# A change to a kernel

A Trainium2 kernel in raw Bass. Each change is traced through the code before it is run; then its result is given, and at the end why.

## The inputs

From the reference program:

~~~python
kernel_name = 'mk_gnn_resnorm_d2_gnn_r8_b2e21c'
~~~

The reference program's inputs, by name, type and shape:

~~~text
x: float32 [12500, 128]
src: int32 [212500]
dst: int32 [212500]
edge_type_8: int32 [212500]
edge_weight: float32 [212500]
L0_gnn_W_msg: float32 [128, 128]
L0_gnn_b_msg: float32 [128]
L0_gnn_W_out: float32 [128, 128]
L0_gnn_b_out: float32 [128]
L1_gnn_w1: float32 [8, 128, 128]
L1_gnn_sl1: float32 [128, 128]
L1_gnn_b1: float32 [128]
L1_gnn_w2: float32 [8, 128, 128]
L1_gnn_sl2: float32 [128, 128]
L1_gnn_b2: float32 [128]
~~~

## The kernel

This version passes the check below. Parts that the changes do not touch are left out, as marked.

~~~python
from contextlib import ExitStack
import concourse.bass as bass
from concourse import mybir
P = 128
F32 = mybir.dt.float32
I32 = mybir.dt.int32
ALU = mybir.AluOpType
ACT = mybir.ActivationFunctionType
AX = mybir.AxisListType.X
UNROLL = 4
RING = 2 * UNROLL
TPG = 8
HALF = TPG // 2
GROUP = TPG * P
ROWS = 104
NO_NODE = float(1 << 20)
ROW = 1079
HALVES = 2
LAG_TRIM = 2
FETCHES = 2
EIGHT = 8
MOST = 80
LN_EPS = 1e-5
class Block:
    def __init__(self, b, first, u, ring=UNROLL, late=0):
        self.b = b
        self.n = b + first
        self.u = u % ring
        self.late = late
class At:
    def __init__(self, s, u):
        self.s = s
        self.u = u
        self.static = isinstance(s, int)
    def block(self, behind, count, first=0):
        if self.static and not 0 <= self.s + self.u - behind < count:
            return None
        return Block(self.s + (self.u - behind), first, self.u - behind)
    def group(self, q, per_step, count, first=0):
        g = self.s * per_step + (self.u * per_step + q)
        if self.static and not 0 <= g < count:
            return None
        return Block(g, first, self.u * per_step + q, RING, 1)
def pipeline(eng, emit, steps, full):
    lo = -(-(full[0] + UNROLL) // UNROLL)
    hi = max(full[1] // UNROLL, lo)
    for s in range(lo * UNROLL):
        emit(At(s - s % UNROLL, s % UNROLL))
    if hi > lo:
        with eng.Fori(lo, hi) as i:
            for u in range(UNROLL):
                emit(At(i * UNROLL, u))
    for s in range(hi * UNROLL, steps):
        emit(At(s - s % UNROLL, s % UNROLL))
def need(eng, sem, value):
    if isinstance(value, int) and value <= 0:
        return
    eng.wait_ge(sem, value)
def build(nc, x, src, dst, edge_type, edge_weight, W_msg, b_msg, W_out, b_out,
          w1, sl1, b1, w2, sl2, b2, out):
    N, D = x.shape
    E = src.shape[0]
    R = w1.shape[0]
    assert D == P
    BLOCKS = -(-N // P)
    NP = BLOCKS * P
    TAIL = N - (BLOCKS - 1) * P
    GROUPS = -(-(-(-E // GROUP)) // RING) * RING
    EXTRA = -(-BLOCKS // RING) * RING
    SLOTS = -(-(GROUPS + EXTRA) // ROWS) * ROWS
    CHUNKS = SLOTS // ROWS
    assert GROUPS == 2 * ROWS and UNROLL % 2 == 0
    LAG = -(-(GROUPS // 2 * P - N) // P) + 1
    PAIR = RING // UNROLL
    TRIMMED = -(-E // ROW)
    SIDE = -(-TRIMMED // HALVES)
    FULL = E // ROW
    COUNT = (GROUPS, TRIMMED, TRIMMED)
    FIRST = (0, GROUPS, GROUPS + TRIMMED)
    LAGS = (LAG, LAG_TRIM, LAG_TRIM)
    RD = R * D
    H = RD // 2
    ctx = ExitStack()
    with ctx:
        def sb(name, shape, dt=F32):
            return ctx.enter_context(nc.sbuf_tensor(name, shape, dt))
        def sem(name):
            return ctx.enter_context(nc.semaphore(name))
        def ring_sems(name, n):
            return [sem(f"{name}{i}") for i in range(n)]
        msg_table = nc.dram_tensor("msg_table", (N, D), F32, kind="Internal").ap()
        rel_tables = [nc.dram_tensor(f"rel_table{i}", (NP * R, D), F32, kind="Internal").ap()
                      for i in range(2)]
        x1_dram = nc.dram_tensor("x1_dram", (NP, D), F32, kind="Internal").ap()
        kind_line = nc.dram_tensor("kind_line", (NP + P,), F32, kind="Internal").ap()
# ... lines 96 to 112 left out
        br = [sb(f"br{i}", [P, 1]) for i in range(2)]
# ... lines 114 to 129 left out
        raws = [[a.bitcast(I32) for a in parts_of[0:3]] + [parts_of[3]],
                [spare[:, k, :].bitcast(I32) for k in range(3)] + [spare[:, 3, :]]]
# ... lines 132 to 158 left out
        before = sb("before", [P, P])
        quads = rows[0:ROWS, 0:RING // 2, :, :].rearrange("p u t (n f) -> p (u t n) f", f=4)
        sorted_dram = nc.dram_tensor("sorted_edges", (SLOTS * GROUP, 4), F32,
# ... lines 162 to 167 left out
        bank = [ctx.enter_context(nc.psum_tensor(f"bank{i}", [P, 512], F32)) for i in range(8)]
# ... lines 169 to 177 left out
        s_const = sem("s_const")
        s_w = sem("s_w")
        s_raw = [ring_sems(f"s_raw{c}", 4) for c in range(2)]
        class LayoutSems:
            def __init__(self, name):
                if name == "lay":
                    self.clear = sem(f"{name}_clear")
                self.dve = sem(f"{name}_dve")
                self.flt = sem(f"{name}_flt")
                self.tr = sem(f"{name}_tr")
                self.te = sem(f"{name}_te")
                self.low = sem(f"{name}_low")
                self.cnt = sem(f"{name}_cnt")
                self.flag = sem(f"{name}_flag")
        lay, lay2 = LayoutSems("lay"), LayoutSems("lay2")
# ... lines 193 to 203 left out
        class NodeSems:
            def __init__(self, name, ln=False, table=False):
                if ln or not table or name == "msg":
                    self.xin = ring_sems(f"{name}_xin", UNROLL)
# ... lines 208 to 242 left out
            def __init__(self, name):
                self.index = sem(f"{name}_index")
                self.rows = [ring_sems(f"{name}_rows{k}", 2) for k in range(RING)]
                self.hot = sem(f"{name}_hot")
                self.scaled = sem(f"{name}_scaled")
                self.ready = sem(f"{name}_ready")
                self.prod = sem(f"{name}_prod")
                self.added = sem(f"{name}_added")
# ... lines 251 to 269 left out
        IN_ORDER = 2
        LOADS = [1, 3]
        BATCHES = 8
        def load_edges(eng, c):
            if c:
                eng.wait_ge(lay.clear, 1)
            for k, a in enumerate((src, dst, edge_type, edge_weight)):
                left = min(E - c * ROWS * GROUP, ROWS * GROUP)
                full, part = divmod(left, GROUP)
                at, done = c * ROWS * GROUP, 0
                for m in ([full] if full == ROWS else [full // 16 * 16, full % 16]):
                    eng.dma_start(raws[c][k][done:done + m, :],
                                  a[at:at + m * GROUP].rearrange("(p n) -> p n", p=m)
                                  ).then_inc(s_raw[c][k], 16)
                    at, done = at + m * GROUP, done + m
                if part:
                    eng.dma_start(raws[c][k][done:done + 1, 0:part],
                                  a[at:at + part].rearrange("(p n) -> p n", p=1)
                                  ).then_inc(s_raw[c][k], 16)
        def load_sorted(eng):
            for c in range(CHUNKS):
                need(eng, lay2.tr, BATCHES * c)
                eng.dma_start(quads, sorted_dram[c * ROWS * GROUP:(c + 1) * ROWS * GROUP, :]
                              .rearrange("(p n) f -> p n f", p=ROWS)).then_inc(s_quads, 16)
        def dve_layout(sems, chunks, sorted_edges):
            link = [0]
            def linked(ins):
                ins.then_inc(sems.dve, 1)
                link[0] += 1
                nc.vector.wait_ge(sems.dve, link[0])
            if not sorted_edges:
                for k, empty in enumerate((0, int(NO_NODE), 0, 0)):
                    ins = nc.vector.memset(raws[1][k][96:ROWS, :], empty)
                ins.then_inc(sems.clear, 1)
            f_src, f_rel, f_place = (a[0:ROWS, :] for a in flt)
            for c in range(chunks):
                if sorted_edges:
                    e_src, e_dst, e_type = (quads[:, :, f] for f in range(3))
                    nc.vector.wait_ge(s_quads, 16 * (c + 1))
                else:
                    e_src, e_dst, e_type = (raws[c][f][0:ROWS, :] for f in range(3))
                    nc.vector.wait_ge(s_raw[c][0], 16 * LOADS[c])
                need(nc.vector, sems.tr, BATCHES * c - 6)
                nc.vector.tensor_copy(f_src, e_src).then_inc(sems.flt, 1)
                if not sorted_edges:
                    nc.vector.tensor_copy(ids[0][0:ROWS, c, :], e_src[:, GROUP - P:GROUP])
                if not sorted_edges:
                    nc.vector.wait_ge(s_raw[c][1], 16 * LOADS[c])
                linked(nc.vector.tensor_reduce(out=low[:, c:c + 1], in_=e_dst, axis=AX,
                                               op=ALU.min))
                linked(nc.vector.tensor_scalar(low[:, c:c + 1], low[:, c:c + 1], float(N), None,
                                               ALU.min))
                need(nc.vector, sems.tr, BATCHES * c - 4)
                linked(nc.vector.tensor_scalar(f_place, e_dst, low[:, c:c + 1], None,
                                               ALU.subtract))
                need(nc.vector, sems.tr, BATCHES * c - 2)
                if not sorted_edges:
                    linked(nc.vector.tensor_scalar(f_rel, f_place, float(P), None, ALU.is_ge))
                    linked(nc.vector.tensor_reduce(out=beyond[:, c:c + 1], in_=f_rel, axis=AX,
# ... lines 329 to 335 left out
            ins = nc.vector.tensor_copy(base_row[0:1, 0:chunks * ROWS],
                                        bank[0][0:1, 0:chunks * ROWS])
            if not sorted_edges:
                nc.vector.wait_ge(sems.cnt, 1)
                ins = nc.vector.tensor_scalar(fault[0:1, 0:1], bank[1][0:1, 0:1],
                                              float(E - GROUPS * GROUP), None, ALU.add)
            ins.then_inc(sems.flag, 1)
        def pe_layout(sems, chunks, sorted_edges):
            batch = 0
            for c in range(chunks):
                e_weight = quads[:, :, 3] if sorted_edges else raws[c][3][0:ROWS, :]
                links = 3 if sorted_edges else 6
                for k, a in enumerate((flt[0][0:ROWS, :], flt[2][0:ROWS, :], flt[1][0:ROWS, :],
                                       e_weight)):
                    if k == 1:
                        nc.tensor.wait_ge(sems.dve, links * c + 3)
                    elif k < 3:
                        nc.tensor.wait_ge(sems.flt, 2 * c + (1 if k == 0 else 2))
                    elif not sorted_edges:
                        nc.tensor.wait_ge(s_raw[c][3], 16 * LOADS[c])
                    for h in range(2):
                        need(nc.tensor, sems.te, batch - 7)
                        for j in range(HALF):
                            t = h * HALF + j
                            ins = nc.tensor.transpose(bank[batch % 8][:, j * ROWS:(j + 1) * ROWS],
                                                      a[:, t * P:(t + 1) * P],
                                                      ident[0:ROWS, 0:ROWS])
# ... lines 363 to 365 left out
            for c in range(chunks):
                ins = nc.tensor.matmul(bank[0][0:1, c * ROWS:(c + 1) * ROWS], low[:, c:c + 1],
                                       ident[0:ROWS, 0:ROWS], start=True, stop=True)
            ins.then_inc(sems.low, 1)
# ... lines 370 to 389 left out
        EP = max(d for d in range(1, P + 1) if E % d == 0)
        TILES = E // EP
        PARTS = -(-TILES // GROUP)
        while TILES % PARTS:
            PARTS += 1
        PT = TILES // PARTS
# ... lines 396 to 411 left out
        def dve_sort():
            v = nc.vector
            links = [0]
            def linked(ins):
                ins.then_inc(s_link, 1)
                links[0] += 1
                v.wait_ge(s_link, links[0])
            v.wait_ge(lay.te, BATCHES * IN_ORDER)
            v.wait_ge(s_drained, 1)
            linked(v.memset(quads, 0.0))
            v.memset(quads[:, :, 1:2], NO_NODE).then_inc(s_blank, 1)
            linked(v.memset(fill[:, :], 0.0))
            for n in range(2 * PARTS):
# ... lines 425 to 448 left out
                    def then(ins):
                        ins.then_inc(s_link, 1)
                        step[0] += 1
                        v.wait_ge(s_link, t * each + (first + step[0]))
# ... lines 453 to 506 left out
        def pass_waits(eng, sem):
            eng.sem_inc(sem, 1)
        def rows_in(st):
            return TAIL if isinstance(st.b, int) and st.b == BLOCKS - 1 else P
        def span(st, n=P):
            if isinstance(st.b, int):
                return slice(st.b * P, st.b * P + n)
            return bass.ds(st.b * P, n)
        def loaded(st):
            return (st.n - st.u + UNROLL) * (16 // UNROLL)
        IDX_LEAD = 3
        EARLY = RING
        def group_cols(a, st, lead):
            return a[:, at_index(st.b + lead), :]
        def at_index(b, size=1):
            return slice(b, b + size) if isinstance(b, int) else bass.ds(b, size)
        def gathered(st, h):
            full = (st.n - st.u + RING * (1 + st.late)) * (16 * HALF // RING)
            if st.late or h == 0:
                return full
            return full - 16 * sum(n <= st.n and n % RING == st.u
                                   for a in (by_sync, by_act) for n in a.uses)
# ... lines 529 to 541 left out
        def act_ready(layer, sems, st):
            other, m = fetched_by(layer, st)
            nc.scalar.wait_ge(sems.hot, st.n + 1)
            for h in range(2):
                if layer == 0:
                    nc.scalar.wait_ge(sems.scaled, st.n * 2 + (h + 1))
                    own = h and other is not None
                    if own:
                        nc.scalar.activation(other.tile(m), other.tile(m), ACT.Relu)
# ... lines 551 to 583 left out
        def early_gathers():
            nc.gpsimd.wait_ge(lay.te, 2)
            for g in range(EARLY):
                if g == RING // 2:
                    nc.gpsimd.wait_ge(lay.te, BATCHES * IN_ORDER)
                    nc.gpsimd.wait_ge(lay.flag, 1)
                static_gather(0, g)
        def pe_convert(g):
# ... lines 592 to 608 left out
        def act_convert(g):
            for h in range(2):
                i = 2 * g + h
                nc.scalar.wait_ge(s_turned, i + 1)
                need(nc.scalar, s_product, i - 1)
                nc.scalar.activation(sheet_feat[:, h, :], ps_t[h][:, :], ACT.Copy
                                     ).then_inc(s_feat, 1)
        class Fetch:
# ... lines 617 to 633 left out
            def number(self, layer, g):
                return self.base[layer] + self.groups[layer].index(g)
            def tile(self, m):
                return extra[self.name][:, m % FETCHES, :]
            def wait(self, eng, m):
                eng.wait_ge(s_fetched[self.name][m % FETCHES], 16 * P * (m // FETCHES + 1))
            def eight(self, eng, layer, step, k):
# ... lines 641 to 649 left out
                if part == 0:
# ... lines 651 to 654 left out
                    else:
                        eng.wait_ge(lay.flag, 1)
                table = rel_tables[layer - 1] if layer else msg_table
                _, at = nc.values_load_multi_w_load_instructions(
# ... lines 659 to 661 left out
                for j in range(EIGHT):
                    row = part * EIGHT + j
                    eng.dma_start(self.tile(m)[row:row + 1, :], table[bass.ds(at[j], 1), :]
# ... lines 665 to 667 left out
        def fetched_by(layer, st):
            if not st.late:
                for a in (by_sync, by_act):
                    if st.b in a.groups[layer]:
                        return a, a.number(layer, st.b)
            return None, 0
        def dve_group(layer, sems, st, lead, spots=place):
# ... lines 675 to 682 left out
            if layer == 0:
# ... lines 684 to 686 left out
                for h in range(2):
# ... lines 688 to 691 left out
                    for j in range(HALF):
# ... lines 693 to 695 left out
                        if other is not None and t == TPG - 1:
                            other.wait(nc.vector, m)
                            tile = other.tile(m)
# ... lines 699 to 703 left out
        def dve_add(sems, st, lead, bases=base_row):
            k = st.u % 2
            base = nc.vector.value_load(bases[0:1, at_index(st.b + lead)], min_val=0,
                                        max_val=N)
            nc.vector.wait_ge(sems.prod, st.n + 1)
            need(nc.vector, sems.added, st.n)
            window = agg[:, bass.ds(base, P)]
            nc.vector.tensor_tensor(out=window, in0=window, in1=ps_edge[k][:, 0:P],
                                    op=ALU.add).then_inc(sems.added, 1)
        def pe_group(layer, sems, st):
            k = st.u % 2
            other, m = fetched_by(layer, st)
            for h in range(2):
                nc.tensor.wait_ge(sems.ready, st.n * 2 + (h + 1))
                for j in range(HALF):
                    t = h * HALF + j
                    tile = rows[:, st.u, t, :]
                    if other is not None and t == TPG - 1:
                        tile = other.tile(m)
# ... lines 723 to 725 left out
        def edge_step(eng, layer, sems, at, groups, lead, first):
            steps = groups // PAIR
            if eng is nc.scalar:
                if at.static and at.s + at.u == 0:
                    for s in range(IDX_LEAD):
                        act_index(layer, sems, Block(s, first // PAIR, s), lead, first)
                ahead = at.block(-IDX_LEAD, steps, first // PAIR)
                if ahead is not None:
                    act_index(layer, sems, ahead, lead, first)
            for q in range(PAIR):
                st = at.group(q, PAIR, groups, first)
                if eng is nc.vector:
# ... lines 738 to 740 left out
                    if last is not None:
                        dve_add(sems, last, lead)
                elif st is not None:
                    if eng is nc.scalar:
                        act_ready(layer, sems, st)
                    elif eng is nc.gpsimd:
                        pool_gather(layer, sems, st, at.block(0, steps, first // PAIR))
                    elif eng is nc.tensor:
                        pe_group(layer, sems, st)
        def edge_loop(eng, layer, sems, groups, lead, first):
            steps = groups // PAIR
            pipeline(eng, lambda at: edge_step(eng, layer, sems, at, groups, lead, first),
                     steps + (eng is nc.vector), (1, steps - IDX_LEAD))
        QUAD = 4
        SHEET = QUAD * P
        SHEETS = -(-N // SHEET)
        CUT = (N - (SHEETS - 1) * SHEET) // QUAD
        assert N % QUAD == 0
        sheet_in = tab[:, :, 0:QUAD * D]
        sheet_out = tab[:, :, QUAD * D:2 * QUAD * D]
        sheet_feat = raws[0][0].bitcast(F32).rearrange("p (k n) -> p k n", k=2)
        ZERO = -(-(NP + P) // SHEETS)
        def parts(st):
            return CUT if isinstance(st.b, int) and st.b == SHEETS - 1 else P
        def move_sheet(eng, st, slot, dram, load, semaphores):
            r = parts(st)
            runs = [(0, r)] if r % 16 == 0 else [(0, r // 16 * 16), (r // 16 * 16, r)]
            for n, (p0, p1) in enumerate(runs):
                if p0 == p1:
                    continue
                far = dram[at_index(st.b * SHEET + p0 * QUAD, (p1 - p0) * QUAD), :].rearrange(
                    "(p u) d -> p (u d)", u=QUAD)
                side = slot[p0:p1, st.u, :]
                to, of = (side, far) if load else (far, side)
                eng.dma_start(to, of).then_inc(semaphores[st.u] if n == 0 else s_cut, 16)
        def load_sheet(eng, st):
            need(eng, msg_sems.xuse, st.n - UNROLL + 1)
            move_sheet(eng, st, sheet_in, x, True, msg_sems.xin)
        def message_table(eng):
            s = msg_sems
            def emit(at):
                st = at.block(0, SHEETS)
                if eng is nc.sync and st is not None:
                    eng.wait_ge(s.tabd, st.n + 1)
                    move_sheet(eng, st, sheet_out, msg_table, False, s.tst)
                    ahead = at.block(-UNROLL, SHEETS)
                    if ahead is not None:
                        load_sheet(eng, ahead)
                if eng is nc.tensor and st is not None:
                    r = parts(st)
                    eng.wait_ge(s.xin[st.u], loaded(st))
                    if r % 16:
                        eng.wait_ge(s_cut, 16)
                    need(eng, s.feat, st.n - 1)
                    for u in range(QUAD):
                        ins = eng.transpose(ps_t[st.u % 2][:, u * P:u * P + r],
                                            sheet_in[0:r, st.u, u * D:(u + 1) * D],
                                            ident[0:r, 0:r])
                    ins.then_inc(s.xuse, 1)
                if eng is nc.scalar and st is not None:
                    eng.wait_ge(s.xuse, st.n + 1)
                    need(eng, s.prod, st.n - 1)
                    w = slice(0, parts(st))
                    to, of = (a.rearrange("p (u n) -> p u n", u=QUAD)[:, :, w]
                              for a in (sheet_feat[:, st.u % 2, :], ps_t[st.u % 2][:, :]))
                    eng.activation(to, of, ACT.Copy).then_inc(s.feat, 1)
                    piece = agg[:, st.b * ZERO:min((st.b + 1) * ZERO, NP + P)]
                    eng.activation(piece, ones[:, 0:1].to_broadcast([P, piece.shape[1]]), ACT.Copy,
                                   scale=0.0).then_inc(s_zero, 1)
                if eng is nc.vector and st is not None:
                    r = parts(st)
                    eng.wait_ge(s.prod, st.n + 1)
                    need(eng, s.tst[st.u], loaded(st) - 16)
                    eng.tensor_copy(sheet_out[0:r, st.u, :], ps_sheet[st.u % 2][0:r, :]
                                    ).then_inc(s.tabd, 1)
                    dve_fit(st.b - FIT_FROM)
                st = at.block(1, SHEETS)
                if eng is nc.tensor and st is not None:
                    r = parts(st)
                    eng.wait_ge(s.feat, st.n + 1)
                    need(eng, s.tabd, st.n - 1)
                    for u in range(QUAD):
                        ins = eng.matmul(ps_sheet[st.u % 2][0:r, u * D:(u + 1) * D],
                                         sheet_feat[:, st.u % 2, u * P:u * P + r], wm[:, :],
                                         start=True, stop=True)
                    ins.then_inc(s.prod, 1)
                    if st.b == FIT_FROM + FIT_BEATS * HALVES + 1:
                        pe_fit()
            for n in range(SHEETS + (eng is nc.tensor)):
                emit(At(n - n % UNROLL, n % UNROLL))
        PRODUCTS = (3, 0)
        LAST_STAGE = (4, 1, 2)
        LAST_TRIM = (6, 3, 2)
        LOAD_AHEAD = 2
        def batch_end(st):
            return st.u == UNROLL - 1 or (isinstance(st.b, int) and st.b == BLOCKS - 1)
        def short_batch(st):
            return batch_end(st) and st.u < UNROLL - 1
        def batch(st):
            size = (st.u + 1) * P
            if isinstance(st.b, int):
                return slice((st.b - st.u) * P, (st.b - st.u) * P + size)
            return bass.ds((st.b - st.u) * P, size)
        def table_free(eng, sems, st, trim):
            need(eng, sems.taba, st.n)
            need(eng, sems.tabd, st.n)
            if trim:
                need(eng, sems.pick, PICKS * st.n - 1)
            if st.u == 0:
                need(eng, sems.own, st.n)
            if batch_end(st) and not (trim and short_batch(st)):
                need(eng, sems.agg, st.n - st.u)
        def act_start(layer, sems, st):
            nc.scalar.activation(agg[:, batch(st)], ps_self[:, 0:(st.u + 1) * P],
                                 ACT.Identity, bias=br[layer][:, :]
                                 ).then_inc(sems.agg, st.u + 1)
# ... lines 857 to 896 left out
        def pe_own(layer, sems, st, trim):
            own = feat[:, 0:st.u + 1, :].rearrange("p u n -> p (u n)")
            nc.tensor.matmul(ps_self[:, 0:(st.u + 1) * P], ws[layer][:, :], own, start=True,
                             stop=not trim).then_inc(sems.own, st.u + 1)
# ... lines 901 to 939 left out
        PICKS = 4
        OWN_ROWS = 6
        def own_row_of(b, r=P):
            k = b % OWN_ROWS
            return own_row[0:r, k * D:(k + 1) * D]
# ... lines 945 to 960 left out
        def dve_own_row(sems, st):
            need(nc.vector, sems.joined, st.n - OWN_ROWS + 1)
            nc.vector.wait_ge(sems.pick, PICKS * st.n + 3)
            nc.vector.tensor_reduce(out=own_row_of(st.b),
                                    in_=picked[:, :].rearrange("p (r e) -> p e r", r=R), axis=AX,
                                    op=ALU.add).then_inc(sems.pick, 1)
        def dve_nodes(layer, stage, trim):
            sems = node_sems[layer]
            st = stage(PRODUCTS[layer] + 1) if layer < 2 else None
            if st is not None:
                nc.vector.wait_ge(sems.prod, st.n + 1)
                need(nc.vector, sems.tst[st.u], loaded(st) - 16)
                nc.vector.tensor_copy(tab[:, st.u, 0:H], ps_tab[0][:, :]).then_inc(sems.tabd, 1)
                if trim:
                    dve_pick(layer, sems, st)
# ... lines 976 to 1010 left out
        def sync_nodes(layer, stage, trim):
# ... lines 1012 to 1019 left out
            if st is not None:
                nc.sync.wait_ge(sems.tabd, st.n + 1)
                nc.sync.wait_ge(sems.taba, st.n + 1)
                table = rel_tables[layer].rearrange("(n r) d -> n (r d)", r=R)
                nc.sync.dma_start(table[span(st), :], tab[:, st.u, :]).then_inc(sems.tst[st.u], 16)
            st = stage(2) if layer != 1 else None
            if st is not None:
                nc.sync.wait_ge(sems.norm, st.n + 1)
                r = P if layer == 0 else rows_in(st)
                to = x1_dram if layer == 0 else out
                nc.sync.dma_start(to[span(st, r), :], normed[0:r, st.u, :]
                                  ).then_inc(sems.nst[st.u], 16)
        def node_step(eng, layer, at, lag, trim=False):
            run = {nc.scalar: act_nodes, nc.tensor: pe_nodes, nc.vector: dve_nodes,
                   nc.sync: sync_nodes}.get(eng)
            if run is not None:
                run(layer, lambda j: at.block(lag + j, BLOCKS), trim)
        def node_loop(eng, layer):
            last = LOAD_AHEAD + LAST_STAGE[layer]
            pipeline(eng, lambda at: node_step(eng, layer, at, LOAD_AHEAD), BLOCKS + last,
                     (last, BLOCKS - 1))
        def half_rows(c):
            return min(SIDE, TRIMMED - c * SIDE)
        def slot_of(k, c, kind=F32):
            a = slots[k][0:half_rows(c), :]
            return a if kind == F32 else a.bitcast(kind)
        def load_half(eng, c, k, a, beyond=0):
            at, full = c * SIDE * ROW, min(FULL - c * SIDE, SIDE)
            done = 0
            for m in (full // 16 * 16, full % 16):
                far = bass.AP(a.tensor, a.offset + at + done * ROW,
                              [[ROW, m], [1, ROW + beyond]])
                eng.dma_start(slots[k].bitcast(I32)[done:done + m, 0:ROW + beyond], far
                              ).then_inc(s_halves[c], 16)
                done += m
            left = E - (c * SIDE + done) * ROW
            if done < half_rows(c):
                eng.dma_start(slots[k].bitcast(I32)[done:done + 1, 0:left],
                              a[E - left:E].rearrange("(p n) -> p n", p=1)
                              ).then_inc(s_halves[c], 16)
        LOADS2 = [2, 3]
        FIT_FROM = 6
        FIT_BEATS = 6
        def blank_tail(k, value):
            return nc.vector.memset(slots[k].bitcast(I32)[96:half_rows(1), :], value)
        def sync_fit(eng):
            eng.wait_ge(lay.tr, BATCHES * IN_ORDER)
            load_half(eng, 0, 0, dst, 1)
            load_half(eng, 0, 1, src)
            eng.wait_ge(s_pads, 1)
            load_half(eng, 1, 2, dst, 1)
            load_half(eng, 1, 3, src)
        fit_links = [0]
        def dve_fit(n):
            v = nc.vector
            def linked(ins):
                ins.then_inc(s_fit, 1)
                fit_links[0] += 1
                v.wait_ge(s_fit, fit_links[0])
            if n == -FIT_FROM:
                v.wait_ge(lay.tr, BATCHES * IN_ORDER)
                blank_tail(3, 0)
                blank_tail(2, N).then_inc(s_pads, 1)
            if n == FIT_BEATS * HALVES + 3:
                dve_verdict(linked)
            if not 0 <= n < FIT_BEATS * HALVES:
                return
            c, k = divmod(n, FIT_BEATS)
            r = half_rows(c)
            d, e = slot_of(2 * c, c, I32), slot_of(2 * c + 1, c, I32)
            misfit, steps = slot_of(2 * c + 1, c), slot_of(4, c)
            col = slice(c, c + 1)
            if k == 0:
                v.wait_ge(s_halves[c], 16 * 2 * LOADS2[c])
                linked(v.tensor_copy(low2[0:r, col], d[:, 0:1]))
                v.tensor_scalar(low2m[0:r, col], low2[0:r, col], float(P), None, ALU.subtract)
                linked(v.tensor_tensor(out=length[0:r, col], in0=d[:, ROW:ROW + 1],
                                       in1=d[:, 0:1], op=ALU.subtract))
                v.tensor_scalar(faults[0:r, c, 1:2], length[0:r, col], float(MOST), None,
                                ALU.is_gt)
                v.tensor_tensor(out=faults[0:r, c, 2:3], in0=length[0:r, col],
                                in1=fewest[0:r, col], op=ALU.is_lt)
                v.tensor_tensor(out=faults[0:r, c, 3:4], in0=low2[0:r, col],
                                in1=least2[0:r, col], op=ALU.is_lt)
            if k == FIT_BEATS - 1:
                linked(v.tensor_reduce(out=faults[0:r, c, 0:1], in_=misfit[:, 0:ROW], axis=AX,
                                       op=ALU.add))
                return
            at, w = k // 2 * 512, min(512, ROW - k // 2 * 512)
            part, held = slice(at, at + w), bank[3][0:r, 0:w]
            if k % 2 == 0:
                linked(v.tensor_copy(held, d[:, part]))
                linked(v.tensor_tensor(out=steps[:, part], in0=d[:, at + 1:at + w + 1], in1=held,
                                       op=ALU.subtract))
            if k % 2 or w < 512:
                linked(v.tensor_tensor(out=held, in0=e[:, part], in1=held, op=ALU.not_equal))
                linked(v.scalar_tensor_tensor(out=held, in0=held, scalar=-1.0,
                                              in1=steps[:, part], op0=ALU.add, op1=ALU.add))
                linked(v.tensor_tensor(out=misfit[:, part], in0=held, in1=steps[:, part],
                                       op=ALU.mult))
        FIT_LINKS = HALVES * (3 * 5 + 3)
        ps_fit = bank[2]
        def pe_fit():
            nc.tensor.wait_ge(s_fit, FIT_LINKS)
            for c in range(HALVES):
                r = half_rows(c)
                nc.tensor.matmul(ps_fit[0:1, 0:4], ones[0:r, 0:1], faults[0:r, c, :],
                                 start=c == 0, stop=c == HALVES - 1)
            for c in range(HALVES):
                r = half_rows(c)
                at = 8 + c * SIDE
                ins = nc.tensor.matmul(ps_fit[0:1, at:at + r], low2[0:r, c:c + 1],
                                       ident[0:r, 0:r], start=True, stop=True)
            ins.then_inc(s_fitted, 1)
        def dve_verdict(linked):
            v = nc.vector
            v.wait_ge(s_fitted, 1)
            v.tensor_copy(base2[0:1, 0:TRIMMED], ps_fit[0:1, 8:8 + TRIMMED])
            linked(v.tensor_reduce(out=fault[0:1, 1:2], in_=ps_fit[0:1, 0:4], axis=AX,
                                   op=ALU.add))
            linked(v.tensor_tensor(out=fault[0:1, 1:2], in0=fault[0:1, 1:2],
                                   in1=low2[0:1, 0:1], op=ALU.add))
            linked(v.tensor_tensor(out=fault[0:1, 1:2], in0=fault[0:1, 1:2],
                                   in1=fault[0:1, 0:1], op=ALU.add))
            v.tensor_scalar(unfit_sb[0:1, 0:1], fault[0:1, 1:2], float(GROUPS * GROUP // 2),
                            None, ALU.min).then_inc(s_verdict, 1)
        KINDS, MIXED, PACKED = STAGES_DONE = (1, 2, 3)
        STAGES = len(STAGES_DONE)
        KIND_BITS = 4
        DEPTH = (ROW - 1).bit_length()
        SHORT = MOST.bit_length()
        BUILD_KIND, BUILD_PACK = 0, DEPTH + 1
        BEATS = DEPTH + SHORT + 2
        PIECE = 2 * P
        held_all = bank[5][:, 2 * P:4 * P]
        held_int = held_all.bitcast(I32)
        trim_links = [0]
        def trim_beats(step):
            if 4 <= step < 10:
                return [(0, 2 * (step - 4)), (0, 2 * (step - 4) + 1)]
            if 10 <= step < 18:
                return [(0, step + 2)]
            if 26 <= step < 26 + BEATS:
                return [(1, step - 26)]
            return []
        TURNS = {20: (0, 0), 22: (0, 1), 48: (1, 0), 50: (1, 1)}
        RELOAD = 14
        def dve_trim(step):
            v = nc.vector
            def linked(ins):
                ins.then_inc(s_trim, 1)
                trim_links[0] += 1
                v.wait_ge(s_trim, trim_links[0])
            def closer(bit, low_bits):
                by = 1 << bit
                for at in range(0, ROW, PIECE):
                    w = min(PIECE, ROW - at)
                    piece, moved = word[:, at:at + w], held_int[0:r, 0:w]
                    linked(v.tensor_scalar(moved, piece, low_bits + bit, 1,
                                           ALU.logical_shift_right, ALU.bitwise_and))
                    linked(v.tensor_tensor(out=moved, in0=piece, in1=moved, op=ALU.mult))
                    linked(v.tensor_tensor(out=piece, in0=piece, in1=moved, op=ALU.subtract))
                    to = max(at - by, 0)
                    if at + w > by:
                        behind = word[:, to:at + w - by]
                        linked(v.tensor_tensor(out=behind, in0=behind,
                                               in1=moved[:, to + by - at:w], op=ALU.add))
            if step == RELOAD - 2:
                blank_tail(1, 0)
                blank_tail(2, 0)
                blank_tail(0, N).then_inc(s_pads, 1)
            for c, beat in trim_beats(step):
                r = half_rows(c)
                d, e, kind, _, word = (slot_of(k, c, I32) for k in range(5))
                word = word[:, 0:ROW]
                steps = slot_of(3, c)
                low = low2[0:r, c:c + 1]
                if beat == BUILD_KIND:
                    v.wait_ge(s_halves[c], 16 * LOADS2[c] * (4 if c == 0 else 5))
                    need(v, s_unpacked, 2 * c)
                    for at in range(0, ROW, P):
                        w = min(P, ROW - at)
                        part, held = slice(at, at + w), held_all[0:r, 0:w]
                        linked(v.tensor_scalar(held, d[:, part], low, None, ALU.subtract))
                        linked(v.scalar_tensor_tensor(out=steps[:, part],
                                                      in0=d[:, at + 1:at + w + 1], scalar=low,
                                                      in1=held, op0=ALU.subtract,
                                                      op1=ALU.subtract))
                        linked(v.scalar_tensor_tensor(out=held, in0=held, scalar=-float(at),
                                                      in1=columns[0:r, 0:w], op0=ALU.add,
                                                      op1=ALU.subtract))
                        linked(v.scalar_tensor_tensor(out=held, in0=held,
                                                      scalar=-float(1 << KIND_BITS),
                                                      in1=kind[:, part], op0=ALU.mult,
                                                      op1=ALU.add))
                        linked(v.tensor_tensor(out=word[:, part], in0=held, in1=steps[:, part],
                                               op=ALU.mult))
                elif beat < BUILD_PACK:
                    closer(beat - 1, KIND_BITS)
                    if beat == DEPTH:
# ... lines 1220 to 1223 left out
                        v.sem_inc(s_stage, 1)
                elif beat == BUILD_PACK:
                    for at in range(0, ROW, PIECE):
                        w = min(PIECE, ROW - at)
                        part, held = slice(at, at + w), held_all[0:r, 0:w]
                        linked(v.tensor_scalar(held, e[:, part], float(R * P), None, ALU.mult))
                        linked(v.scalar_tensor_tensor(out=held, in0=kind[:, part],
# ... lines 1231 to 1251 left out
            def linked(ins):
                ins.then_inc(s_trim, 1)
                trim_links[0] += 1
                v.wait_ge(s_trim, trim_links[0])
# ... lines 1256 to 1261 left out
            def tiled(a):
                return a.rearrange("p (j g) -> p j g", j=HALF)
# ... lines 1264 to 1275 left out
        def pe_trim(step):
            c, h = TURNS[step]
            r = half_rows(c)
            n = list(TURNS).index(step)
            nc.tensor.wait_ge(s_stage, STAGES * c + PACKED)
            nc.tensor.wait_ge(edge_main.added, step * PAIR)
            for j in range(HALF):
                t = h * HALF + j
                ins = nc.tensor.transpose(ps_edge[1][:, j * r:(j + 1) * r],
                                          slot_of(3, c)[:, t * P:(t + 1) * P], ident[0:r, 0:r])
            ins.then_inc(s_laid, 1)
            nc.tensor.wait_ge(s_unpacked, n + 1)
        def sync_trim(eng, step):
# ... lines 1289 to 1308 left out
            if 0 <= b < BLOCKS:
                r = TAIL if b == BLOCKS - 1 else P
                eng.wait_ge(s_line, 16 * min(2 * b + 5, TRIMMED))
                need(eng, s_kind, 16 * b)
                eng.dma_start(kind_of[0:r, b:b + 1],
# ... lines 1314 to 1350 left out
        def fused_loop(eng, layer):
            lag = LAGS[layer]
            steps = (-(-COUNT[layer] // PAIR) if eng is nc.gpsimd else
                     BLOCKS + lag + LAST_TRIM[layer])
            for s in range(steps):
                at = At(s - s % UNROLL, s % UNROLL)
                fused_edges(eng, layer, s)
                if eng is nc.scalar and at.block(lag, BLOCKS) is not None:
                    eng.wait_ge(edge_main.added,
                                min(s * PAIR + 1, COUNT[layer]) + FIRST[layer])
                node_step(eng, layer, at, lag, True)
                if layer == 0 and eng is nc.vector:
                    dve_trim(s)
                if layer == 0 and eng is nc.sync:
                    sync_trim(eng, s)
                elif eng is nc.sync:
                    for k in range(by_sync.rates[layer] // EIGHT):
                        by_sync.eight(eng, layer, s, k)
        def all_stored(eng, ring, blocks=BLOCKS):
            for u in range(UNROLL):
                eng.wait_ge(ring[u], 16 * len(range(u, blocks, UNROLL)))
        def tables_ready(eng, layer):
            if layer == 0:
                all_stored(eng, msg_sems.tst, SHEETS)
                need(eng, s_cut, 32 if CUT % 16 else 0)
            else:
                all_stored(eng, node_sems[layer - 1].tst)
        def layers(eng, unfit):
            def before_edges(layer, trim=False):
                if eng is nc.gpsimd:
                    tables_ready(eng, layer)
                    if layer == 1 and trim:
                        eng.wait_ge(s_unpacked, len(TURNS))
                if eng is nc.vector and layer:
                    eng.wait_ge(node_sems[layer - 1].agg, BLOCKS)
            def before_nodes(layer):
                if eng is nc.sync and layer == 2:
                    all_stored(eng, node_sems[0].nst)
# ... lines 1389 to 1394 left out
                for layer in range(3):
                    before_edges(layer)
                    if eng is not nc.sync:
                        first = layer * (GROUPS + EXTRA)
                        edge_loop(eng, layer, edge_main, GROUPS, 0, first)
                        eng.wait_ge(edge_main.added, first + GROUPS)
                        edge_loop(eng, layer, edge_main, EXTRA, GROUPS, first + GROUPS)
                        eng.wait_ge(edge_main.added, first + GROUPS + EXTRA)
                    before_nodes(layer)
                    if eng is not nc.gpsimd:
                        node_loop(eng, layer)
        def window_check(eng):
            eng.wait_ge(s_verdict, 1)
            return eng.value_load(unfit_sb[0:1, 0:1], min_val=0, max_val=GROUPS * GROUP)
        weights = (
            (wm[:, :], W_msg), (wo[:, :], W_out), (bo[:, :], b_out.partition_broadcast(P)),
            (bm[:, :], b_msg.partition_broadcast(P)),
            (ws[0][:, :], sl1), (ws[1][:, :], sl2),
            (br[0][:, :], b1.unsqueeze(1)), (br[1][:, :], b2.unsqueeze(1)),
            (wr[0][:, :].rearrange("p (r e) -> p r e", r=R), w1.rearrange("r d e -> d r e")),
            (wr[1][:, :].rearrange("p (r e) -> p r e", r=R), w2.rearrange("r d e -> d r e")))
        WEIGHTS = 16 * len(weights)
        @block.sync
        def _(eng):
            load_edges(eng, 0)
            load_edges(eng, 1)
            for b in range(UNROLL):
                load_sheet(eng, Block(b, 0, b))
            sync_fit(eng)
            message_table(eng)
            unfit = window_check(eng)
            with eng.If(unfit != 0):
                sync_sort(eng)
            layers(eng, unfit)
            for ring in (node_sems[0].tst, node_sems[0].nst, node_sems[1].tst, node_sems[2].nst):
                all_stored(eng, ring)
        @block.gpsimd
        def _(eng):
            eng.iota(columns[:, :], [[1, P]], base=0, channel_multiplier=0,
                     allow_small_or_imprecise_dtypes=True)
            eng.iota(least[:, :], [[ROWS * P // 2, IN_ORDER]], base=P // 2 - LAG * P,
                     channel_multiplier=P // 2, allow_small_or_imprecise_dtypes=True)
            eng.iota(least2[:, :], [[SIDE * P // 2, HALVES]], base=P // 2 - LAG_TRIM * P,
                     channel_multiplier=P // 2, allow_small_or_imprecise_dtypes=True)
            eng.memset(kind_of[:, :], 0.0)
            eng.memset(fewest[:, :], float(ROW - GROUP)).then_inc(s_const, 1)
            eng.memset(ones[:, :], 1.0)
            eng.memset(eps[:, :], LN_EPS)
            eng.memset(ident[:, :], 0.0).then_inc(s_const, 1)
            eng.wait_ge(s_const, 2)
            eng.affine_select(out=fewest[:, :], in_=fewest[:, :], compare_op=ALU.is_ge, fill=0.0,
                              base=FULL - 1, pattern=[[-SIDE, HALVES]], channel_multiplier=-1)
            eng.affine_select(out=ident[:, :], in_=ident[:, :], compare_op=ALU.not_equal,
                              fill=1.0, base=0, pattern=[[-1, P]], channel_multiplier=1)
            eng.affine_select(out=before[:, :], in_=ones[:, :], compare_op=ALU.is_ge,
                              fill=0.0, base=-1, pattern=[[1, P]], channel_multiplier=-1
                              ).then_inc(s_const, 1)
            early_gathers()
            unfit = window_check(eng)
            with eng.If(unfit != 0):
                pool_sort()
            layers(eng, unfit)
        @block.vector
        def _(eng):
            eng.wait_ge(s_const, 3)
            dve_layout(lay, IN_ORDER, False)
            message_table(eng)
            unfit = window_check(eng)
            with eng.If(unfit != 0):
                dve_sort()
                dve_layout(lay2, CHUNKS, True)
                eng.wait_ge(lay2.te, BATCHES * CHUNKS)
                eng.wait_ge(lay2.flag, 1)
            eng.wait_ge(s_zero, SHEETS)
            eng.wait_ge(lay.te, BATCHES * IN_ORDER)
            eng.wait_ge(s_w, WEIGHTS)
            eng.wait_ge(msg_sems.tabd, SHEETS)
            eng.tensor_copy(ps_columns, columns[:, :])
            eng.tensor_copy(ps_bm, bm[:, :]).then_inc(s_spread, 1)
            eng.wait_ge(s_spread, 1)
            layers(eng, unfit)
        @block.tensor
        def _(eng):
            eng.wait_ge(s_const, 3)
            pe_layout(lay, IN_ORDER, False)
            eng.wait_ge(s_w, WEIGHTS)
            message_table(eng)
            unfit = window_check(eng)
            with eng.If(unfit != 0):
                pe_sort()
                pe_layout(lay2, CHUNKS, True)
            layers(eng, unfit)
        @block.scalar
        def _(eng):
            for to, a in weights:
                eng.dma_start(to, a).then_inc(s_w, 16)
            act_layout(lay, IN_ORDER)
            message_table(eng)
            unfit = window_check(eng)
            with eng.If(unfit != 0):
                act_layout(lay2, CHUNKS)
            eng.wait_ge(s_w, WEIGHTS)
            layers(eng, unfit)
_INS = ['x', 'src', 'dst', 'edge_type_8', 'edge_weight', 'L0_gnn_W_msg', 'L0_gnn_b_msg',
        'L0_gnn_W_out', 'L0_gnn_b_out', 'L1_gnn_w1', 'L1_gnn_sl1', 'L1_gnn_b1', 'L1_gnn_w2',
        'L1_gnn_sl2', 'L1_gnn_b2']
def kernel(**inputs):
# ... lines 1502 to 1504 left out
    from concourse.bass_utils import run_bass_kernel_spmd as _run
    nc = _bacc.Bacc("TRN2", target_bir_lowering=False, num_devices=1)
    arrays, args = {}, []
    for name in _INS:
        a = _np.ascontiguousarray(inputs[name])
        arrays[f"in_{name}_dram"] = a
        args.append(nc.dram_tensor(f"in_{name}_dram", a.shape, _mybir.dt.from_np(a.dtype),
                                   kind="ExternalInput").ap())
    args.append(nc.dram_tensor("out_0_dram", inputs["x"].shape, _mybir.dt.float32,
# ... lines 1514 to 1518 left out
~~~

## The check

Each version is built for the chip and then run in the instruction-level simulator with its race detector on. The run must end, and the outputs must be finite and agree with the reference within bounds. A version can fail by a data race, a semaphore race, a deadlock, NaN or inf, wrong values, a read of memory that it has not written, or a refusal by the build. The simulator fills memory that was never written with NaN and refuses most reads of bytes that still belong to an earlier tile.

## Change 1, to the kernel above

~~~diff
--- before.py
+++ after.py
@@ -297,10 +297,6 @@
                 ins.then_inc(sems.dve, 1)
                 link[0] += 1
                 nc.vector.wait_ge(sems.dve, link[0])
-            if not sorted_edges:
-                for k, empty in enumerate((0, int(NO_NODE), 0, 0)):
-                    ins = nc.vector.memset(raws[1][k][96:ROWS, :], empty)
-                ins.then_inc(sems.clear, 1)
             f_src, f_rel, f_place = (a[0:ROWS, :] for a in flt)
             for c in range(chunks):
                 if sorted_edges:
@@ -781,11 +777,11 @@
             def emit(at):
                 st = at.block(0, SHEETS)
                 if eng is nc.sync and st is not None:
-                    eng.wait_ge(s.tabd, st.n + 1)
-                    move_sheet(eng, st, sheet_out, msg_table, False, s.tst)
                     ahead = at.block(-UNROLL, SHEETS)
                     if ahead is not None:
                         load_sheet(eng, ahead)
+                    eng.wait_ge(s.tabd, st.n + 1)
+                    move_sheet(eng, st, sheet_out, msg_table, False, s.tst)
                 if eng is nc.tensor and st is not None:
                     r = parts(st)
                     eng.wait_ge(s.xin[st.u], loaded(st))
@@ -1058,8 +1054,8 @@
                               a[E - left:E].rearrange("(p n) -> p n", p=1)
                               ).then_inc(s_halves[c], 16)
         LOADS2 = [2, 3]
-        FIT_FROM = 6
-        FIT_BEATS = 6
+        FIT_FROM = 4
+        FIT_BEATS = 7
         def blank_tail(k, value):
             return nc.vector.memset(slots[k].bitcast(I32)[96:half_rows(1), :], value)
         def sync_fit(eng):
@@ -1105,18 +1101,50 @@
                 linked(v.tensor_reduce(out=faults[0:r, c, 0:1], in_=misfit[:, 0:ROW], axis=AX,
                                        op=ALU.add))
                 return
-            at, w = k // 2 * 512, min(512, ROW - k // 2 * 512)
-            part, held = slice(at, at + w), bank[3][0:r, 0:w]
-            if k % 2 == 0:
+            held_all = bank[3][0:r, :]
+            def piece(at):
+                w = min(512, ROW - at)
+                return slice(at, at + w), held_all[:, 0:w]
+            def held_dst(at):
+                part, held = piece(at)
                 linked(v.tensor_copy(held, d[:, part]))
-                linked(v.tensor_tensor(out=steps[:, part], in0=d[:, at + 1:at + w + 1], in1=held,
+            def step_of(at):
+                part, held = piece(at)
+                linked(v.tensor_tensor(out=steps[:, part],
+                                       in0=d[:, part.start + 1:part.stop + 1], in1=held,
                                        op=ALU.subtract))
-            if k % 2 or w < 512:
+            def differs(at):
+                part, held = piece(at)
                 linked(v.tensor_tensor(out=held, in0=e[:, part], in1=held, op=ALU.not_equal))
+            def excess(at):
+                part, held = piece(at)
                 linked(v.scalar_tensor_tensor(out=held, in0=held, scalar=-1.0,
                                               in1=steps[:, part], op0=ALU.add, op1=ALU.add))
+            def misfits(at):
+                part, held = piece(at)
                 linked(v.tensor_tensor(out=misfit[:, part], in0=held, in1=steps[:, part],
                                        op=ALU.mult))
+            if k == 0:
+                held_dst(0)
+                step_of(0)
+            elif k == 1:
+                differs(0)
+                excess(0)
+            elif k == 2:
+                misfits(0)
+                held_dst(512)
+            elif k == 3:
+                step_of(512)
+                differs(512)
+            elif k == 4:
+                excess(512)
+                misfits(512)
+            else:
+                held_dst(1024)
+                step_of(1024)
+                differs(1024)
+                excess(1024)
+                misfits(1024)
         FIT_LINKS = HALVES * (3 * 5 + 3)
         ps_fit = bank[2]
         def pe_fit():
@@ -1159,10 +1187,10 @@
                 return [(0, 2 * (step - 4)), (0, 2 * (step - 4) + 1)]
             if 10 <= step < 18:
                 return [(0, step + 2)]
-            if 26 <= step < 26 + BEATS:
-                return [(1, step - 26)]
+            if 26 <= step < 26 + 2 * BEATS and step % 2 == 0:
+                return [(1, (step - 26) // 2)]
             return []
-        TURNS = {20: (0, 0), 22: (0, 1), 48: (1, 0), 50: (1, 1)}
+        TURNS = {20: (0, 0), 22: (0, 1), 68: (1, 0), 70: (1, 1)}
         RELOAD = 14
         def dve_trim(step):
             v = nc.vector
@@ -1410,16 +1438,19 @@
             (wm[:, :], W_msg), (wo[:, :], W_out), (bo[:, :], b_out.partition_broadcast(P)),
             (bm[:, :], b_msg.partition_broadcast(P)),
             (ws[0][:, :], sl1), (ws[1][:, :], sl2),
-            (br[0][:, :], b1.unsqueeze(1)), (br[1][:, :], b2.unsqueeze(1)),
+            (br[0][:, :], b1.unsqueeze(1)), (br[1][:, :], b2.unsqueeze(1)))
+        rel_weights = (
             (wr[0][:, :].rearrange("p (r e) -> p r e", r=R), w1.rearrange("r d e -> d r e")),
             (wr[1][:, :].rearrange("p (r e) -> p r e", r=R), w2.rearrange("r d e -> d r e")))
-        WEIGHTS = 16 * len(weights)
+        WEIGHTS = 16 * (len(weights) + len(rel_weights))
         @block.sync
         def _(eng):
             load_edges(eng, 0)
             load_edges(eng, 1)
             for b in range(UNROLL):
                 load_sheet(eng, Block(b, 0, b))
+            for to, a in rel_weights:
+                eng.dma_start(to, a).then_inc(s_w, 16)
             sync_fit(eng)
             message_table(eng)
             unfit = window_check(eng)
@@ -1449,6 +1480,11 @@
             eng.affine_select(out=before[:, :], in_=ones[:, :], compare_op=ALU.is_ge,
                               fill=0.0, base=-1, pattern=[[1, P]], channel_multiplier=-1
                               ).then_inc(s_const, 1)
+            eng.wait_ge(s_const, 3)
+            for k, empty in enumerate((0, int(NO_NODE), 0, 0)):
+                ins = eng.memset(raws[1][k][96:ROWS, :], empty)
+            ins.then_inc(lay.clear, 1)
+            eng.wait_ge(lay.clear, 1)
             early_gathers()
             unfit = window_check(eng)
             with eng.If(unfit != 0):
~~~

### Trace

1. Hunks in order.
 - `dve_layout`: the four VectorE memsets of `raws[1][k][96:ROWS, :]` and the `sems.clear` increment go.
 - `message_table`, sync branch: `load_sheet(ahead)` now precedes the `tabd` wait and the store. It touches `tab`, `xuse`, `xin`, `tst` and `s_cut`.
 - `FIT_FROM` 6 to 4, `FIT_BEATS` 6 to 7.
 - `dve_fit` body split into helpers over `bank[3]`, slots 0 to 4 and `s_fit`.
 - `trim_beats` for half 1 at every second step; `TURNS` 48, 50 become 68, 70.
 - `rel_weights` moves two DMAs from the scalar queue to the sync queue, on `s_w`.
 - GpSimd gains a wait on `s_const`, four memsets, the `lay.clear` increment and a wait.

2. Who writes the tail rows before `load_edges(eng, 1)`? Sync executes `eng.wait_ge(lay.clear, 1)`. The only increment is now `ins.then_inc(lay.clear, 1)` on the fourth GpSimd memset, one increment of 1. The three earlier memsets carry none. Do they finish before it? All four cover partitions 96:104, which core 6 alone serves (96 to 111), and the Trainium skill's GPSIMD page says a core starts the next instruction once its share is done. Strict FIFO per core covers the order. VectorE reads after `s_raw[1][k]` reaches 48, and those increments belong to DMAs issued after the `clear` wait, so unfilled tail entries are ordered too. TensorE reads `raws[1][3]` behind `s_raw[c][3]`. Closed.

3. Is the memset legal on GpSimd? The target is `spare` in SBUF, start partition 96, 8 partitions, int32 for k 0 to 2 and fp32 for k 3. No PSUM is involved. 1 << 20 is exact in fp32. The new `s_const` wait needs 3, and its three increments (fewest, ident, before) are all earlier on the same engine. None of them depends on sync. Hence there is no cycle with sync's `clear` wait.

4. Does the sync reorder block? For sheet n, `ahead` is n+4 and `need(xuse, n+1)`. The tensor transposes of sheet n give `xuse` n+1 and require `xin` for n (loaded earlier), and `feat` n-1. Trip n=0: `xuse` 1, from the transpose of sheet 0, whose load was issued before the table. Middle n=10: `xuse` 11 needs sheet 10, loaded at n=6, and `feat` 9. That chain reaches `tabd` 8 or so, behind `tst` of sheets already stored by sync (VectorE at sheet 8 needs the store of sheet 4). Stores up to 9 are already issued at that point. The last four trips have no `ahead`. Closed.

5. Does the load overwrite live data? `sheet_in` is columns 0:4D and `sheet_out` 4D:8D, disjoint. The slot being filled has been read by the transposes counted in `xuse`. For `s_cut`, the tensor waits for 16. The cut load was and is issued before the cut store, and the store waits for `tabd` of that sheet, downstream of that wait. A second increment therefore cannot meet the tensor's wait.

6. Fit schedule. Beats run n = 0 to 13 at sheets 4 to 17; the old ones were 0 to 11 at 6 to 17. `pe_fit` is at 4+14+1 = 19, formerly 6+12+1 = 19. The verdict is at n = 17, sheet 21, formerly n = 15, sheet 21. `blank_tail` fires at n = -4, sheet 0, as before. All of these positions coincide, so the number of sheets needed does not grow.

7. Link count against `FIT_LINKS` = 2*(15+3) = 36. Per half: k=0 gives 2+2, k=1 gives 2, k=2 gives 2, k=3 gives 2, k=4 gives 2, k=5 gives 5, k=6 gives 1. The sum is 18, and two halves give 36, so `pe_fit` waits for exactly the last link.

8. Waits at the earlier start. Sheet 4, k=0: `s_halves[0]` 64, from two load pairs that sync issues before its `s_pads` wait. Half 1 starts at n=7, sheet 11, and wants 96. Those loads need `s_pads`, raised at VectorE sheet 0, which needs sheets 0 and 1, already loaded. No cycle.

9. Data flow across beats. `misfit` and `e` share slot 2c+1. `misfits(0)` writes 0:512 after `differs(0)` read it; `differs(512)` reads 512:1024 afterwards. `held` carries dst from k=2 (`held_dst(512)`) to k=3, and excess inputs from k=3 to k=4; only `dve_fit` is printed as touching `bank[3]` in this phase. The third piece is 1024:1079, w 55, and reads `d` to 1080, inside `ROW + beyond`. The formulas match the old ones, and every step is linked. The local `held_all` is bound before the helpers run and leaves the outer one alone.

10. Could `bank[3]` or slot 4 still be in use by the layout at sheet 4? VectorE passed `prod` 5, which needs `feat` 5 on scalar, issued after `act_layout`, and tensor work after `pe_layout`. The same chain held at sheet 6. The aliasing lines of `slots` are left out; the chain covers the layout engines either way.

11. Trim timing. `DEPTH` = 11, `SHORT` = 7, `BEATS` = 20. Half 1 runs at steps 26, 28, ..., 64. The beat with `DEPTH` is at 26+22 = 48 (was 37), packing begins at 50, and the last beat is at 64. Turns at 68 and 70 follow the last beat; they are even and keep residues 0 and 2 modulo 4 as before. `pe_trim` waits for `added` 136 and 140, below 208, and `s_stage` 6. Gpsimd wants `s_unpacked` 4 only before layer 1. The vector loop has BLOCKS+LAG+6 steps, and 22 sheets already imply over 84 blocks, so step 70 exists.

12. Can sync wait for half 1's kinds before VectorE can reach step 48? The `sync_trim` lines that do this are left out, as is `dve_unpack`. The printed wait is `16 * min(2 * b + 5, TRIMMED)`, two windows per block. With SIDE near 97, half 1 windows are first wanted at b near 46, and half 0's kinds appear only at step 9. At about one block per step, that puts the wanted step in the fifties, after 48. The estimate is not proof, but no printed line shows a cycle.

13. Weights. `WEIGHTS` stays 16*10 = 160 and every printed `s_w` wait is for the full total, so two queues cannot confuse it. Sync issues the two DMAs after the `clear` wait and four unblocked sheet loads, before `sync_fit`. Tensor's wait at `WEIGHTS` thus cannot hold sync back. Destinations and access patterns are unchanged.

14. Weighing. No fault is established. The riskiest new access is the tail memset on GpSimd, closed by `ins.then_inc(lay.clear, 1)` against sync's `eng.wait_ge(lay.clear, 1)`. The remaining doubt is the stretched trim of half 1 against unseen sync lines, where a hang would be the failure. The forecast is a pass.

Verdict before the run: it passes the check (chance of passing: 82 in 100).

### Result

The version passed the check. It also gave the right result on a Trainium2 chip.

## Why change 1 passed

A near version failed with a data race:

~~~text
RaceCondition: Serialization hazard (Pool instruction with Q7 core 6 writing SBUF partitions 96-111 then Pool instruction with Q7 core 0 writing SBUF partitions 96-111): the earlier instruction is Pool instruction #16 and engine Pool is only synchronized with Pool instructions through #13 when the current instruction issues; two Q7 cores both reading, or both writing, the same 16 SBUF partitions at the same time can corrupt data and hang the Pool engine (seen on trn2 hardware). Make the Pool engine wait for the earlier instruction's completion before it issues the current one.
Earlier instruction:
[cut]
~~~

From that version to this one:

~~~diff
--- before.py
+++ after.py
@@ -1481,7 +1481,9 @@
                               fill=0.0, base=-1, pattern=[[1, P]], channel_multiplier=-1
                               ).then_inc(s_const, 1)
+            eng.wait_ge(s_const, 3)
             for k, empty in enumerate((0, int(NO_NODE), 0, 0)):
                 ins = eng.memset(raws[1][k][96:ROWS, :], empty)
             ins.then_inc(lay.clear, 1)
+            eng.wait_ge(lay.clear, 1)
             early_gathers()
             unfit = window_check(eng)
~~~

The easiest place to break is GpSimd, which now writes `raws[1][k][96:ROWS, :]`. The settled rule is that the Q7 cores are counted from the operand's start partition. A memset starting at partition 96 therefore puts core 0 on 96-111. The preceding `affine_select` calls start at partition 0 and put core 6 there. Pool program order does not order different cores; the Trainium skill's GPSIMD page says so.

The near version lacked `eng.wait_ge(s_const, 3)`. Its message names exactly this pair: core 6 writing 96-111 in Pool #16, then core 0 writing the same partitions, with Pool synchronized only through #13. #16 is likely the `affine_select` into `before`, since `eng.wait_ge(s_const, 2)` stands ahead of the three selects. In this version that select's increment brings `s_const` to 3, and the memsets wait for it.

After them `eng.wait_ge(lay.clear, 1)` holds later Pool work in the same way. The message does not test that second wait on its own (not run).

For the loads, sync's wait on `lay.clear` orders the DMAs after the memsets. All four memsets use the same core, so the one increment on the last covers them. The re-split fit still makes 36 links, which matches `FIT_LINKS`.

The trace in hindsight. Step 2 is false: "core 6 alone serves (96 to 111)"; counted from start partition 96, it is core 0. Steps 2 and 3 therefore miss the hazard with the earlier start-0 selects. Step 3 checked that `s_const` can reach 3 but not what that wait protects. Step 2's ordering of the four memsets still holds, on core 0. Step 14 repeats the miss: the `lay.clear` pair closes the memsets against sync's loads, but only `eng.wait_ge(s_const, 3)` closes them against the earlier selects. Step 4's "`tabd` 8 or so" is 7: the matmul of sheet 8, ahead of sheet 10's transposes, needs `tabd` 7; no cycle follows. Steps 7 and 11 recount correctly: 18 links per half, last beat at step 64. Step 12 rested on an estimate over left-out `sync_trim` and `dve_unpack` lines. The passing run settles that doubt for this case: no hang.

To carry over. When memsets on a partition slice move to GpSimd, count the Q7 cores from each operand's start partition, and check for a completion wait between neighbouring Pool instructions whose different cores touch the same 16 partitions.
